# Staged input and late-weight loads in the first attention phase: split x semaphores, SP load schedule, merged bias semaphore

A Trainium2 kernel in raw Bass, reviewed for correctness before it was run.

## The reference

~~~python
import numpy as np
import jax
import jax.numpy as jnp
def _softmax(x, axis=-1):
    return jax.nn.softmax(x, axis=axis)
def _gelu(x):
    return jax.nn.gelu(x, approximate=True)
def _silu(x):
    return jax.nn.silu(x)
def _sigmoid(x):
    return jax.nn.sigmoid(x)
def _layernorm(x, axis=-1, eps=1e-05):
    m = jnp.mean(x, axis=axis, keepdims=True)
    v = jnp.var(x, axis=axis, keepdims=True)
    return (x - m) / jnp.sqrt(v + eps)
def _scatter_add(tgt, idx, src, axis=0):
    return tgt.at[idx].add(src)
def _segment_sum(src, seg, n):
    return jax.ops.segment_sum(src, seg, n)
kernel_name = 'mk_cond_seq_d2_seqx_r4_2fb039'
def setup_inputs(seed: int=0):
    np.random.seed(seed)
    _w = jnp.asarray
    def _rec_inputs():
        import jax
        import jax.numpy as jnp
        _rk = jax.random.key(seed)
        x = 7.22e-05 + 1 * jax.random.normal(jax.random.fold_in(_rk, 1), (32, 256, 256), jnp.float32)
        _lenS = 256 - jax.random.randint(jax.random.fold_in(_rk, 7), (32,), 0, max(1, 256 // 4) + 1, jnp.int32)
        _lenS2 = 256 - jax.random.randint(jax.random.fold_in(_rk, 8), (32,), 0, max(1, 256 // 4) + 1, jnp.int32)
        cond_1024 = 0.0061147 + 1.02565 * jax.random.normal(jax.random.fold_in(_rk, 11), (32, 256), jnp.float32)
        return (x, cond_1024)
    x, cond_1024 = _rec_inputs()
    def _L0_cond_setup():
        import jax, jax.numpy as jnp
        import numpy as np
        DIM = 256
        MLP_RATIO = 4
        EPS = 1e-06
        def rmsnorm(x, w):
            return x * jax.lax.rsqrt(jnp.mean(x * x, axis=-1, keepdims=True) + EPS) * w
        def film(x, cond, w, b):
            ss = cond @ w + b
            scale, shift = jnp.split(ss, 2, axis=-1)
            return x * (1.0 + scale[:, None, :]) + shift[:, None, :]
        key = jax.random.key(seed)
        ks = jax.random.split(key, 16)
        B, N, D = (4, 512, DIM)
        H = D * MLP_RATIO
        s = lambda fan_in: 1.0 / np.sqrt(fan_in)
        return {'x': jax.random.normal(ks[0], (B, N, D), jnp.float32), 'cond': jax.random.normal(ks[1], (B, D), jnp.float32), 'norm1_w': jnp.ones((D,), jnp.float32), 'film1_w': jax.random.normal(ks[2], (D, 2 * D), jnp.float32) * s(D), 'film1_b': jnp.zeros((2 * D,), jnp.float32), 'q_w': jax.random.normal(ks[3], (D, D), jnp.float32) * s(D), 'q_b': jnp.zeros((D,), jnp.float32), 'k_w': jax.random.normal(ks[4], (D, D), jnp.float32) * s(D), 'k_b': jnp.zeros((D,), jnp.float32), 'v_w': jax.random.normal(ks[5], (D, D), jnp.float32) * s(D), 'v_b': jnp.zeros((D,), jnp.float32), 'proj_w': jax.random.normal(ks[6], (D, D), jnp.float32) * s(D), 'proj_b': jnp.zeros((D,), jnp.float32), 'norm2_w': jnp.ones((D,), jnp.float32), 'film2_w': jax.random.normal(ks[7], (D, 2 * D), jnp.float32) * s(D), 'film2_b': jnp.zeros((2 * D,), jnp.float32), 'mlp_w1': jax.random.normal(ks[8], (D, H), jnp.float32) * s(D), 'mlp_b1': jnp.zeros((H,), jnp.float32), 'mlp_w2': jax.random.normal(ks[9], (H, D), jnp.float32) * s(H), 'mlp_b2': jnp.zeros((D,), jnp.float32)}
    _L0_cond_all = _L0_cond_setup()
    _L0_cond_in = {k: v for k, v in _L0_cond_all.items() if k in ('norm1_w', 'film1_w', 'film1_b', 'q_w', 'q_b', 'k_w', 'k_b', 'v_w', 'v_b', 'proj_w', 'proj_b', 'norm2_w', 'film2_w', 'film2_b', 'mlp_w1', 'mlp_b1', 'mlp_w2', 'mlp_b2')}
    del _L0_cond_all
    def _L1_cond_setup():
        import jax, jax.numpy as jnp
        import numpy as np
        EPS = 1e-06
        def _ln(x):
            m = jnp.mean(x, axis=-1, keepdims=True)
            v = jnp.mean(jnp.square(x - m), axis=-1, keepdims=True)
            return (x - m) * jax.lax.rsqrt(v + EPS)
        def _modulate(x, shift, scale):
            return x * (1.0 + scale[:, None]) + shift[:, None]
        key = jax.random.key(seed)
        B, S, H, NH = (8, 256, 256, 16)
        ks = jax.random.split(key, 12)
        s = lambda k, sh: jax.random.normal(k, sh, dtype=jnp.float32) * 0.02
        return {'x': jax.random.normal(ks[0], (B, S, H), dtype=jnp.float32), 'c': jax.random.normal(ks[1], (B, H), dtype=jnp.float32), 'w_ada': s(ks[2], (H, 6 * H)), 'b_ada': jnp.zeros((6 * H,), dtype=jnp.float32), 'w_qkv': s(ks[3], (H, 3 * H)), 'w_proj': s(ks[4], (H, H)), 'b_proj': jnp.zeros((H,), dtype=jnp.float32), 'w_mlp1': s(ks[5], (H, 4 * H)), 'b_mlp1': jnp.zeros((4 * H,), dtype=jnp.float32), 'w_mlp2': s(ks[6], (4 * H, H)), 'b_mlp2': jnp.zeros((H,), dtype=jnp.float32)}
    _L1_cond_all = _L1_cond_setup()
    _L1_cond_in = {k: v for k, v in _L1_cond_all.items() if k in ('w_ada', 'b_ada', 'w_qkv', 'w_proj', 'b_proj', 'w_mlp1', 'b_mlp1', 'w_mlp2', 'b_mlp2')}
    del _L1_cond_all
    return {'x': x, 'cond_1024': cond_1024, 'L0_cond_norm1_w': _L0_cond_in['norm1_w'], 'L0_cond_film1_w': _L0_cond_in['film1_w'], 'L0_cond_film1_b': _L0_cond_in['film1_b'], 'L0_cond_q_w': _L0_cond_in['q_w'], 'L0_cond_q_b': _L0_cond_in['q_b'], 'L0_cond_k_w': _L0_cond_in['k_w'], 'L0_cond_k_b': _L0_cond_in['k_b'], 'L0_cond_v_w': _L0_cond_in['v_w'], 'L0_cond_v_b': _L0_cond_in['v_b'], 'L0_cond_proj_w': _L0_cond_in['proj_w'], 'L0_cond_proj_b': _L0_cond_in['proj_b'], 'L0_cond_norm2_w': _L0_cond_in['norm2_w'], 'L0_cond_film2_w': _L0_cond_in['film2_w'], 'L0_cond_film2_b': _L0_cond_in['film2_b'], 'L0_cond_mlp_w1': _L0_cond_in['mlp_w1'], 'L0_cond_mlp_b1': _L0_cond_in['mlp_b1'], 'L0_cond_mlp_w2': _L0_cond_in['mlp_w2'], 'L0_cond_mlp_b2': _L0_cond_in['mlp_b2'], 'L1_cond_w_ada': _L1_cond_in['w_ada'], 'L1_cond_b_ada': _L1_cond_in['b_ada'], 'L1_cond_w_qkv': _L1_cond_in['w_qkv'], 'L1_cond_w_proj': _L1_cond_in['w_proj'], 'L1_cond_b_proj': _L1_cond_in['b_proj'], 'L1_cond_w_mlp1': _L1_cond_in['w_mlp1'], 'L1_cond_b_mlp1': _L1_cond_in['b_mlp1'], 'L1_cond_w_mlp2': _L1_cond_in['w_mlp2'], 'L1_cond_b_mlp2': _L1_cond_in['b_mlp2']}
def reference(x, cond_1024, L0_cond_norm1_w, L0_cond_film1_w, L0_cond_film1_b, L0_cond_q_w, L0_cond_q_b, L0_cond_k_w, L0_cond_k_b, L0_cond_v_w, L0_cond_v_b, L0_cond_proj_w, L0_cond_proj_b, L0_cond_norm2_w, L0_cond_film2_w, L0_cond_film2_b, L0_cond_mlp_w1, L0_cond_mlp_b1, L0_cond_mlp_w2, L0_cond_mlp_b2, L1_cond_w_ada, L1_cond_b_ada, L1_cond_w_qkv, L1_cond_w_proj, L1_cond_b_proj, L1_cond_w_mlp1, L1_cond_b_mlp1, L1_cond_w_mlp2, L1_cond_b_mlp2):
    import jax
    import jax.numpy as jnp
    def _L0_cond_ref(x, cond, norm1_w, film1_w, film1_b, q_w, q_b, k_w, k_b, v_w, v_b, proj_w, proj_b, norm2_w, film2_w, film2_b, mlp_w1, mlp_b1, mlp_w2, mlp_b2):
        import jax, jax.numpy as jnp
        import numpy as np
        DIM = 256
        MLP_RATIO = 4
        EPS = 1e-06
        def rmsnorm(x, w):
            return x * jax.lax.rsqrt(jnp.mean(x * x, axis=-1, keepdims=True) + EPS) * w
        def film(x, cond, w, b):
            ss = cond @ w + b
            scale, shift = jnp.split(ss, 2, axis=-1)
            return x * (1.0 + scale[:, None, :]) + shift[:, None, :]
        B, N, D = x.shape
        x_in = x
        h = film(rmsnorm(x, norm1_w), cond, film1_w, film1_b)
        Q = h @ q_w + q_b
        K = h @ k_w + k_b
        V = h @ v_w + v_b
        scores = jnp.einsum('bnd,bmd->bnm', Q, K) * D ** (-0.5)
        attn = jax.nn.softmax(scores, axis=-1)
        out = jnp.einsum('bnm,bmd->bnd', attn, V)
        x = x_in + (out @ proj_w + proj_b)
        x_in = x
        h = film(rmsnorm(x, norm2_w), cond, film2_w, film2_b)
        h = jax.nn.gelu(h @ mlp_w1 + mlp_b1, approximate=False) @ mlp_w2 + mlp_b2
        return x_in + h
    def _L1_cond_ref(x, c, w_ada, b_ada, w_qkv, w_proj, b_proj, w_mlp1, b_mlp1, w_mlp2, b_mlp2):
        import jax, jax.numpy as jnp
        import numpy as np
        EPS = 1e-06
        def _ln(x):
            m = jnp.mean(x, axis=-1, keepdims=True)
            v = jnp.mean(jnp.square(x - m), axis=-1, keepdims=True)
            return (x - m) * jax.lax.rsqrt(v + EPS)
        def _modulate(x, shift, scale):
            return x * (1.0 + scale[:, None]) + shift[:, None]
        B, S, H = x.shape
        NH = 16
        CH = H // NH
        cmod = jax.nn.silu(c) @ w_ada + b_ada
        shift_msa, scale_msa, gate_msa, shift_mlp, scale_mlp, gate_mlp = jnp.split(cmod, 6, axis=-1)
        x_mod = _modulate(_ln(x), shift_msa, scale_msa)
        qkv = x_mod @ w_qkv
        k, q, v = jnp.split(qkv, 3, axis=-1)
        k = k.reshape(B, S, NH, CH)
        q = q.reshape(B, S, NH, CH)
        v = v.reshape(B, S, NH, CH)
        q = q / CH
        w = jnp.einsum('bqhc,bkhc->bhqk', q, k).astype(jnp.float32)
        w = jax.nn.softmax(w, axis=-1)
        y = jnp.einsum('bhqk,bkhc->bqhc', w, v).reshape(B, S, H)
        attn_x = y @ w_proj + b_proj
        x = x + gate_msa[:, None] * attn_x
        x_mod2 = _modulate(_ln(x), shift_mlp, scale_mlp)
        h = jax.nn.gelu(x_mod2 @ w_mlp1 + b_mlp1)
        mlp_x = h @ w_mlp2 + b_mlp2
        x = x + gate_mlp[:, None] * mlp_x
        return x
    x = _L0_cond_ref(x, cond_1024, L0_cond_norm1_w, L0_cond_film1_w, L0_cond_film1_b, L0_cond_q_w, L0_cond_q_b, L0_cond_k_w, L0_cond_k_b, L0_cond_v_w, L0_cond_v_b, L0_cond_proj_w, L0_cond_proj_b, L0_cond_norm2_w, L0_cond_film2_w, L0_cond_film2_b, L0_cond_mlp_w1, L0_cond_mlp_b1, L0_cond_mlp_w2, L0_cond_mlp_b2)
    x = _L1_cond_ref(x, cond_1024, L1_cond_w_ada, L1_cond_b_ada, L1_cond_w_qkv, L1_cond_w_proj, L1_cond_b_proj, L1_cond_w_mlp1, L1_cond_b_mlp1, L1_cond_w_mlp2, L1_cond_b_mlp2)
    return x
_drawn_inputs = setup_inputs
def setup_inputs(seed=0):
    import zlib
    import numpy as np
    out = dict(_drawn_inputs(seed))
    spreads = {'L0_cond_norm1_w': (1.0, 0.2),
     'L0_cond_film1_b': (0.0, 0.1),
     'L0_cond_q_b': (0.0, 0.348),
     'L0_cond_k_b': (0.0, 2.0),
     'L0_cond_v_b': (0.0, 0.1),
     'L0_cond_proj_b': (0.0, 0.1),
     'L0_cond_norm2_w': (1.0, 0.2),
     'L0_cond_film2_b': (0.0, 0.1),
     'L0_cond_mlp_b1': (0.0, 0.1),
     'L0_cond_mlp_b2': (0.0, 0.1),
     'L1_cond_b_ada': (0.0, 0.8),
     'L1_cond_b_proj': (0.0, 0.723),
     'L1_cond_b_mlp1': (0.0, 0.8),
     'L1_cond_b_mlp2': (0.0, 0.788)}
    factors = {'L1_cond_w_ada': 2.84,
     'L1_cond_w_qkv': 6.452,
     'L1_cond_w_proj': 6.412,
     'L1_cond_w_mlp1': 4.553,
     'L1_cond_w_mlp2': 4.214}
    for name, (base, spread) in spreads.items():
        noise = np.random.default_rng([zlib.crc32(name.encode()), seed]).standard_normal(out[name].shape)
        drawn = base * np.exp(spread * noise) if base else spread * noise
        out[name] = jnp.asarray(drawn.astype(out[name].dtype))
    for name, factor in factors.items():
        out[name] = (out[name] * factor).astype(out[name].dtype)
    return out
~~~

## The kernel before

This version passed the check below.

Parts that the change does not touch are left out, as marked.

~~~python
from contextlib import ExitStack
import concourse.bass as bass
from concourse import mybir
from concourse.alu_op_type import AluOpType as ALU
F32 = mybir.dt.float32
F32R = mybir.dt.float32r
ACT = mybir.ActivationFunctionType
AX = mybir.AxisListType.X
P = 128
EPS = 1e-6
UNROLL = 2
PEEL = 10
X_FIRST = 4
class Seq:
    def __init__(self, reg, off):
        self.reg, self.off = reg, off
    def back(self, n):
        return Seq(self.reg, self.off - n)
    @property
    def par(self):
        return self.off % UNROLL
    @property
# ... lines 23 to 31 left out
class Event:
    def __init__(self, sem, per, base=0):
        self.sem, self.per, self.base = sem, per, base
    def by(self, instruction):
        instruction.then_inc(self.sem, 1)
    def wait(self, eng, seq, k=None):
        k = self.per if k is None else k
        if seq.reg is not None or seq.off * self.per + k > 0:
            eng.wait_ge(self.sem, seq.num * self.per + self.base + k)
def run_pipeline(eng, n_seq, max_skew, iteration, first=0, tail=0):
    for i in range(first, PEEL):
# ... lines 43 to 51 left out
def build(nc, a, out, mod_dram):
    NB, S, D = a["x"].shape
    TH, KT = S // P, D // P
    HID = a["L0_cond_mlp_w1"].shape[1]
    HT = HID // P
    NH, CH = 16, D // 16
    assert TH == 2 and KT == 2 and HT == 8 and NB % UNROLL == 0
    root, semaphores, events = ExitStack(), ExitStack(), {}
    def allocator(stack, prefix):
        def sb(name, shape, dt=F32):
            return stack.enter_context(nc.sbuf_tensor(prefix + name, shape, dt))
        def ps(name, shape, dt=F32):
            return stack.enter_context(nc.psum_tensor(prefix + name, shape, dt))
        def sem(name):
            return semaphores.enter_context(nc.semaphore(prefix + name))
        def event(name, per=1):
# ... lines 68 to 71 left out
            else:
                events[name] = Event(semaphores.enter_context(nc.semaphore("e_" + name)), per)
            return events[name]
        return sb, ps, sem, event
    with semaphores, root:
# ... lines 77 to 89 left out
        FIRST, SECOND, LAST = Seq(None, 0), Seq(None, 1), Seq(None, NB - 1)
        class Weight:
# ... lines 92 to 101 left out
            def place_raw(self, sb):
                self.raw = sb("raw_" + self.name, [P, self.t * self.N])
            def load(self, eng):
                eng.dma_start(self.raw[:, :].rearrange("p (t n) -> p t n", t=self.t),
                              self.view.rearrange("(t p) n -> p t n", p=P)).then_inc(self.s_in, 16)
# ... lines 107 to 130 left out
        def mm3(eng, out_ap, pairs, start=True, stop=True, skip=False):
            last = None
            n = len(pairs)
            for i, ((a_hi, a_lo), (b_hi, b_lo)) in enumerate(pairs):
                for k, (l, r) in enumerate(((a_lo, b_hi), (a_hi, b_lo), (a_hi, b_hi))):
                    last = eng.matmul(out_ap, l, r, start=start and i == 0 and k == 0,
                                      stop=stop and i == n - 1 and k == 2, skip_group_check=skip)
            return last
        SLOTS, MAX_SKEW = 16, 5
        def schedule(early, *tables):
            tasks = [(t + early, n) for table in tables for n, t in table.items()]
            assert all(0 <= t < SLOTS * PEEL or t >= SLOTS * NB for t, _ in tasks)
            return [(int(t // SLOTS), n) for t, n in sorted(tasks, key=lambda task: task[0] % SLOTS)]
        def run_tasks(eng, order, tasks, before=lambda name, b: None, once=(), first=0, taken=()):
            def it(i):
                for k, name in order:
                    b = i.back(k)
                    if b.reg is None and (name, b.off) in taken:
                        continue
                    if b.exists(NB) and (name not in once or i.reg is None and i.off == k):
                        before(name, b)
                        tasks[name](b)
# ... lines 153 to 165 left out
        class Norm:
# ... lines 167 to 170 left out
                n = buffers.name
                self.e_mv = event(n + "mv")
                self.e_msq = event("msq") if rms else None
                self.e_var = event(n + "var")
                self.e_rstd = event(n + "rstd")
                self.e_xhat = event(n + "xhat")
                self.e_xc = event(n + "xc") if centred else None
                self.e_T = event(n + "T")
                self.e_hi = event(n + "hhi")
                self.e_lo = event(n + "hlo")
            def stats(self, eng, b, x_in=None):
                if x_in is not None:
                    s, dmas = x_in[2 if b.reg is not None or b.off >= X_FIRST else 1 if b.off else 0]
                    eng.wait_ge(s, 16 * dmas)
                mv = self.mv[:, :].rearrange("p (h c) -> p h c", c=2)
                self.e_rstd.wait(eng, b.back(1))
                self.e_xhat.wait(eng, b.back(1))
                for h in range(TH):
                    eng.bn_stats(self.stat[:, 6 * h:6 * h + 6], x_at(b)[:, h])
                eng.drain()
                for h in range(TH):
                    ins = eng.bn_aggr(self.mv[:, 2 * h:2 * h + 2], self.stat[:, 6 * h:6 * h + 6])
                self.e_mv.by(ins)
                self.e_mv.wait(eng, b)
                if self.rms:
# ... lines 196 to 266 left out
        def phase_l0_attention(mlp, start):
            with ExitStack() as st:
                sb, ps, sem, event = allocator(st, "A_")
                bT, bQ, _, bV, bS, bPT, bR, pmod = banks
                scale0a, shift0a, shift0m = (sb(n, [P, KT * NB]) for n in ("scale0a", "shift0a", "shift0m"))
                scl = float(D) ** -0.5
                biasq = sb("biasq", [P, KT * NB])
                m_hi, m_lo = sb("m_hi", [P, KT * D], F32R), sb("m_lo", [P, KT * D], F32R)
                vp_hi, vp_lo = sb("vp_hi", [P, KT * D], F32R), sb("vp_lo", [P, KT * D], F32R)
                condT, actT = sb("condT", [P, KT * NB]), sb("actT", [P, KT * NB])
                w_film2, w_ada = sb("w_film2", [P, KT * 2 * D]), sb("w_ada", [P, KT * 6 * D])
                b_film2, b_ada, n2 = sb("b_film2", [P, 4]), sb("b_ada", [P, 12]), sb("n2", [P, KT])
                b_gate = sb("b_gate", [NB, 2 * D])
                s_f2, s_ada, s_late, s_mod, s_gate, s_fix2 = (sem(n) for n in ("f2", "ada", "late", "mod", "gate", "fix2"))
                X_REST = 4
                x_in = ((sem("x_0"), 1), (sem("x_first"), 1), (sem("x_rest"), X_REST))
                def load_x(eng, first, n, s):
                    xd = a["x"].rearrange("b (h p) n -> p (b h) n", p=P)
                    xs = xres[:, :].rearrange("p (t n) -> p t n", n=D)
                    c = slice(first * TH, (first + n) * TH)
                    eng.dma_start(xs[:, c], xd[:, c]).then_inc(s, 16)
                def modulation(eng, w, width, cols, rhs, bank, slot):
                    for c in cols:
                        for t in range(KT):
                            m = eng.matmul(bank[:, slot * NB:(slot + 1) * NB],
                                           w[:, t * width + c * P:t * width + (c + 1) * P],
                                           rhs[:, t * NB:(t + 1) * NB], start=t == 0, stop=t == KT - 1)
                        slot += 1
                    return m
                def add_bias(eng, bank, slot, dst, b, lo, norm_w):
                    for t in range(KT):
                        src, o = bank[:, (slot + t) * NB:(slot + t + 1) * NB], dst[:, t * NB:(t + 1) * NB]
                        if norm_w is None:
                            ins = eng.tensor_scalar(o, src, b[:, lo + t:lo + t + 1], None, ALU.add)
                        else:
                            ins = eng.tensor_scalar(o, src, b[:, lo + t:lo + t + 1], norm_w[:, t:t + 1], ALU.add, ALU.mult)
                    return ins
                w_m, w_vp = sb("w_m", [P, KT * D]), sb("w_vp", [P, KT * D])
                cond, orow = sb("cond", [NB, D]), sb("orow", [NB, D])
                w_film1, b_film1, n1 = sb("w_film1", [P, KT * 2 * D]), sb("b_film1", [P, 4]), sb("n1", [P, KT])
                bcol = [sb(n, [P, KT]) for n in ("bq", "bv")]
                s_cond, s_f1, s_b1, s_id, s_T, s_cT, s_fix = (
                    sem(n) for n in ("cond", "f1", "b1", "id", "T", "cT", "fix"))
                s_s0 = sem("s0")
                s_b, s_mm, s_vp, s_vT, s_vpm, s_cp, s_orow = (sem(n) for n in ("b", "mm", "vp", "vT", "vpm", "cp", "orow"))
                s_kT, s_lows = sem("kT"), sem("lows")
                s_qk, s_m, s_bq = (sem(n) for n in ("qk", "m", "bq"))
                w_q, w_k, w_v, w_p = (start.w[n] for n in "qkvp")
                w_qT, w_kT, w_vT = (start.wT[n] for n in "qkv")
                esig, biasj, biaso = start.esig, start.biasj, start.biaso
                p_x, pT, pm, psh, pf1, pc, pqT, pkT = banks
                pbq, pvp, prow = pc, pqT, pkT
                def start_sync(eng):
                    def load(w, v, s):
                        eng.dma_start(w[:, :].rearrange("p (t n) -> p t n", t=KT),
                                      v.rearrange("(t p) n -> p t n", p=P)).then_inc(s, 16)
                    eng.dma_start(cond[:, :], a["cond_1024"]).then_inc(s_cond, 16)
                    load(w_q, a["L0_cond_q_w"], s_qk)
                    load(w_k, a["L0_cond_k_w"], s_qk)
                    load(w_film1, a["L0_cond_film1_w"], s_f1)
                    load_x(eng, 0, 1, x_in[0][0])
                    load(w_v, a["L0_cond_v_w"], s_vp)
                    load(w_p, a["L0_cond_proj_w"], s_vp)
                    load_x(eng, 1, X_FIRST - 1, x_in[1][0])
                    n = (NB - X_FIRST) // X_REST
                    for c in range(X_REST):
                        load_x(eng, X_FIRST + c * n, n, x_in[2][0])
                    load(w_film2, a["L0_cond_film2_w"], s_f2)
                    load(w_ada, a["L1_cond_w_ada"], s_ada)
                    with nc.allow_non_contiguous_dma(reason="bias vectors, one element per partition"):
                        for t, v in ((b_film2, a["L0_cond_film2_b"]), (b_ada, a["L1_cond_b_ada"]),
                                     (n2, a["L0_cond_norm2_w"])):
                            eng.dma_start(t[:, :], v.rearrange("(t p) -> p t", p=P)).then_inc(s_late, 16)
                    for g, lo in enumerate((2 * D, 5 * D)):
                        eng.dma_start(b_gate[:, g * D:(g + 1) * D],
                                      a["L1_cond_b_ada"][lo:lo + D].partition_broadcast(NB)).then_inc(s_late, 16)
                    eng.wait_ge(s_orow, 2)
                    eng.dma_start(mod_dram[2, :, 0:D], orow[:, :]).then_inc(s_orow, 16)
                    eng.wait_ge(s_orow, 2 + 16)
                def start_gpsimd(eng):
                    eng.memset(neghalf[:, :], -0.5)
                    eng.memset(ident[:, :], 0.0).then_inc(s_id, 1)
                    eng.wait_ge(s_id, 1)
                    eng.affine_select(out=ident[:, :], in_=ident[:, :], compare_op=ALU.not_equal, fill=1.0,
                                      base=0, pattern=[[-1, P]], channel_multiplier=1).then_inc(s_id, 1)
                    with nc.allow_non_contiguous_dma(reason="bias vectors, one element per partition"):
                        for t, v, s in [(b_film1, a["L0_cond_film1_b"], s_b1), (n1, a["L0_cond_norm1_w"], s_b1)] + [
                                (t, a[f"L0_cond_{k}_b"], s_b) for t, k in zip(bcol, "qv")]:
                            eng.dma_start(t[:, :], v.rearrange("(t p) -> p t", p=P)).then_inc(s, 16)
                    eng.dma_start(orow[:, :], a["L0_cond_proj_b"].partition_broadcast(NB)).then_inc(s_b, 16)
                    norm.root(eng, FIRST)
                    norm.root(eng, SECOND)
                def start_scalar(eng):
                    eng.wait_ge(s_cT, 1)
                    eng.activation(esig[:, :], condT[:, :], ACT.Exp, scale=-1.0).then_inc(s_cT, 1)
                    eng.wait_ge(s_kT, 1)
                    eng.activation(w_kT[:, :], pkT[:, :], ACT.Copy).then_inc(s_kT, 1)
                    norm.normalize(eng, FIRST)
                    eng.wait_ge(s_s0, 1)
                    norm.evac_hi(eng, FIRST)
                    eng.wait_ge(s_m, 2)
# ... lines 368 to 371 left out
                def start_tensor(eng):
                    eng.wait_ge(s_cond, 16)
                    eng.wait_ge(s_id, 2)
                    for t in range(KT):
                        m = eng.transpose(pc[:, t * NB:(t + 1) * NB], cond[:, t * P:(t + 1) * P], ident[0:NB, 0:NB])
                    m.then_inc(s_T, 1)
                    def transpose_w(w, bank):
                        for c in range(KT):
# ... lines 380 to 391 left out
                    transpose_w(w_q, pqT).then_inc(s_vT, 1)
                    eng.wait_ge(s_f1, 16)
                    eng.wait_ge(s_cT, 1)
                    modulation(eng, w_film1, 2 * D, range(4), condT, pf1, 0).then_inc(s_T, 1)
                    eng.wait_ge(s_kT, 2)
                    eng.wait_ge(s_cp, 1)
# ... lines 398 to 407 left out
                    product(pvp, w_vT, w_p).then_inc(s_vpm, 1)
                    eng.wait_ge(s_bq, 3)
                    for k in range(KT):
                        ins = eng.matmul(prow[0:NB, 0:D], biaso[:, k * NB:(k + 1) * NB], w_p[:, k * D:(k + 1) * D],
                                         start=k == 0, stop=k == KT - 1)
                    ins.then_inc(s_orow, 1)
                def start_vector(eng):
                    eng.wait_ge(s_T, 1)
                    eng.tensor_copy(condT[:, :], pc[:, 0:KT * NB]).then_inc(s_cT, 1)
                    norm.stats(eng, FIRST, x_in)
                    eng.wait_ge(s_vT, 1)
                    eng.tensor_copy(w_qT[:, :], pqT[:, :]).then_inc(s_cp, 1)
                    eng.wait_ge(s_b1, 32)
                    eng.tensor_scalar(b_film1[:, 0:2], b_film1[:, 0:2], 1.0, None, ALU.add).then_inc(s_fix, 1)
                    eng.wait_ge(s_fix, 1)
                    eng.wait_ge(s_T, 2)
                    add_bias(eng, pf1, 0, scale0a, b_film1, 0, n1)
                    add_bias(eng, pf1, 2, shift0a, b_film1, 2, None).then_inc(s_s0, 1)
                    eng.wait_ge(s_m, 1)
                    eng.tensor_scalar(w_m[:, :], pm[:, :], scl, None, ALU.mult).then_inc(s_m, 1)
                    eng.wait_ge(s_b, 16 * 3)
                    eng.wait_ge(s_mm, 1)
                    for t in range(KT):
                        ins = eng.tensor_scalar(biasj[:, t * NB:(t + 1) * NB], psh[:, t * NB:(t + 1) * NB],
                                                bcol[0][:, t:t + 1], None, ALU.add)
                    ins.then_inc(s_bq, 1)
                    norm.evac_lo(eng, FIRST)
                    eng.wait_ge(s_m, 3)
                    eng.tensor_tensor(m_lo[:, :], w_m[:, :], m_hi[:, :].bitcast(F32), ALU.subtract).then_inc(s_lows, 1)
                    eng.wait_ge(s_vT, 2)
                    eng.tensor_copy(w_vT[:, :], pT[:, :]).then_inc(s_vpm, 1)
                    eng.wait_ge(s_mm, 2)
                    for t in range(KT):
                        c = (KT + t) * NB
                        ins = eng.tensor_scalar(biaso[:, t * NB:(t + 1) * NB], psh[:, c:c + NB], bcol[1][:, t:t + 1], None, ALU.add)
                    ins.then_inc(s_bq, 1)
                    eng.wait_ge(s_bq, 3)
                    eng.tensor_scalar(biasq[:, :], pbq[:, 0:KT * NB], scl, None, ALU.mult).then_inc(s_lows, 1)
                    norm.stats(eng, SECOND, x_in)
                    eng.wait_ge(s_vpm, 2)
                    eng.tensor_copy(w_vp[:, :], pvp[:, :]).then_inc(s_cp, 1)
# ... lines 449 to 451 left out
                    eng.tensor_tensor(orow[:, :], prow[0:NB, 0:D], orow[:, :], ALU.add).then_inc(s_orow, 1)
                    eng.wait_ge(s_cT, 2)
                    eng.tensor_scalar(esig[:, :], esig[:, :], 1.0, None, ALU.add).then_inc(s_fix, 1)
                    eng.wait_ge(s_fix, 2)
                    eng.reciprocal(actT[:, :], esig[:, :]).then_inc(s_fix, 1)
                    eng.wait_ge(s_fix, 3)
                    eng.tensor_tensor(actT[:, :], actT[:, :], condT[:, :], ALU.mult).then_inc(s_fix, 1)
                def film2_products(eng):
                    eng.wait_ge(s_f2, 16)
                    eng.wait_ge(s_orow, 2)
                    modulation(eng, w_film2, 2 * D, range(4), condT, pmod, 0)
                def ada_products(eng, cols, slot):
                    eng.wait_ge(s_ada, 16)
                    eng.wait_ge(s_fix, 4)
                    modulation(eng, w_ada, 6 * D, cols, actT, pmod, slot).then_inc(s_mod, 1)
                def gate_products(eng):
                    eng.wait_ge(s_fix2, 4)
                    for g, lo in enumerate((2 * D, 5 * D)):
                        for t in range(KT):
                            m = eng.matmul(pmod[0:NB, g * D:(g + 1) * D], actT[:, t * NB:(t + 1) * NB],
                                           w_ada[:, t * 6 * D + lo:t * 6 * D + lo + D], start=t == 0, stop=t == KT - 1)
                    m.then_inc(s_gate, 1)
                def gate_sums(eng):
                    eng.wait_ge(s_gate, 1)
                    eng.tensor_tensor(gates, pmod[0:NB, :], b_gate[:, :], ALU.add).then_inc(s_gate, 1)
                def mlp_shift(eng):
                    eng.wait_ge(s_gate, 2)
                    mlp.shift_products(eng, pmod, 0, shift0m)
                LATE_PE = {"film2": 54, "ada0": 70, "ada1": 86, "gates": 16 * 5 + 14, "mlp shift": 16 * 6 + 15}
                LATE_DVE = {"modulation": 16 * 5 + 8, "gate sums": 16 * 6 + 8, "mlp bias": 16 * 7 + 8} | {
                    f"w1 lo{n}": 16 * (6 + n) + 13.5 for n in range(4)}
                LATE_ACT = {f"w1 hi{n}": 16 * (5 + n) + 12 for n in range(4)} | {f"w2 hi{n}": 16 * (5 + n) + 15 for n in range(4)}
                LATE_POOL = {f"w2 lo{n}": 16 * (6 + n) + 7 for n in range(4)}
                LATE_SP = {"late loads": 64}
                NEXT_PE = {"B T": 541}
                NEXT_ACT = {"B hi": 546}
                NEXT_DVE = {"B stats": 523, "B xhat": 536.5, "B lo": 547}
                NEXT_POOL = {"B root": 527}
                def late_modulation(eng):
                    eng.wait_ge(s_late, 16 * 5)
                    for b, lo in ((b_film2, 0), (b_ada, 2), (b_ada, 8)):
                        eng.tensor_scalar(b[:, lo:lo + 2], b[:, lo:lo + 2], 1.0, None, ALU.add).then_inc(s_fix2, 1)
                    eng.wait_ge(s_fix2, 3)
                    eng.wait_ge(s_mod, 2)
                    for slot, (dst, b, lo, norm_w) in enumerate((
                            (scale0m, b_film2, 0, n2), (shift0m, b_film2, 2, None),
                            (shift1a, b_ada, 0, None), (scale1a, b_ada, 2, None),
                            (shift1m, b_ada, 6, None), (scale1m, b_ada, 8, None))):
                        ins = add_bias(eng, pmod, 2 * slot, dst, b, lo, norm_w)
                    ins.then_inc(s_fix2, 1)
# ... lines 502 to 509 left out
                orow_bc = [sb(f"orow_bc{u}", [P, D]) for u in range(UNROLL)]
                s_row = [sem(f"row{u}") for u in range(UNROLL)]
                STARTED = [(n, 0) for n in ("stats", "root", "xhat", "T", "hi_h", "lo_h")] + [
                    (n, 1) for n in ("stats", "root", "xhat")]
# ... lines 514 to 520 left out
                T_PE = {"T": 22, "S": 39, "AV": 58, "q": 30, "v": 33, "pT": 52.5}
                T_ACT = {"xhat": 9.5, "hi_h": 23.5, "hi_q": 33.5, "hi_v": 37, "exp": 45, "hi_p": 54.5}
                T_DVE = {"stats": 0.5, "lo_h": 25.5, "lo_q": 35.5, "lo_v": 38, "max": 43.5, "lo_p": 55, "res": 62}
                T_POOL = {"root": 3, "xb": 50}
                T_SP = {"row": 30}
                EARLY = 0
                def tensor(eng):
                    def q_proj(b):
                        if b.reg is None and b.off == 0:
                            eng.wait_ge(s_lows, 1)
                        norm.e_lo.wait(eng, b)
# ... lines 532 to 537 left out
                    def v_proj(b):
                        if b.reg is None and b.off == 0:
                            eng.wait_ge(s_lows, 3)
                        norm.e_lo.wait(eng, b)
# ... lines 542 to 585 left out
                def scalar(eng):
                    def hi_q(b):
                        if b.reg is None and b.off == 0:
                            eng.wait_ge(s_lows, 2)
                        e_q.wait(eng, b)
                        e_s.wait(eng, b.back(1))
                        for t in range(KT):
                            c = slice(t * S, (t + 1) * S)
                            ins = eng.activation(q_hi[:, c], bQ[:, c], ACT.Identity, bias=per_seq(biasq, t, b))
                        e_hi["q"].by(ins)
                    def hi_plain(b, name, bk, dst, e_in, buffers):
# ... lines 597 to 599 left out
                    def exp(b):
# ... lines 601 to 603 left out
                        for h in range(TH):
                            ins = eng.activation(probs[b.par][:, h * S:(h + 1) * S], bS[:, h * S:(h + 1) * S], ACT.Exp,
                                                 bias=negmax[:, h:h + 1], accum_out=psums[b.par][:, h:h + 1])
                        e_exp.by(ins)
                    start_scalar(eng)
                    late = {f"w{w + 1} hi{n}": lambda b, w=w, n=n: mlp.w[w].emit_hi(eng, n, 4) for w in range(2) for n in range(4)}
                    run_tasks(eng, schedule(EARLY, T_ACT, LATE_ACT, NEXT_ACT), late | {
                        "B hi": lambda b: heads["B"].norm.evac_hi(eng, b),
                        "xhat": lambda b: norm.normalize(eng, b), "hi_h": lambda b: norm.evac_hi(eng, b),
                        "hi_q": hi_q,
                        "hi_v": lambda b: hi_plain(b, "v", bV, v_hi[b.par], e_v, UNROLL), "exp": exp,
                        "hi_p": lambda b: hi_plain(b, "p", bPT, pT_hi, e_pT, 1)}, once=LATE_ACT | NEXT_ACT, taken=STARTED)
                def vector(eng):
                    def low_q(b):
# ... lines 618 to 643 left out
                    start_vector(eng)
                    late = {f"w1 lo{n}": lambda b, n=n: mlp.w[0].emit_lo(eng, n, 4, 1) for n in range(4)}
                    run_tasks(eng, schedule(EARLY, T_DVE, LATE_DVE, NEXT_DVE), late | {
                        "B stats": lambda b: heads["B"].norm.stats(eng, b),
                        "B xhat": lambda b: heads["B"].norm.normalize(eng, b),
                        "B lo": lambda b: heads["B"].norm.evac_lo(eng, b),
                        "modulation": lambda b: late_modulation(eng), "gate sums": lambda b: gate_sums(eng),
                        "mlp bias": lambda b: mlp.add_biases(eng, pmod, 0),
                        "stats": lambda b: norm.stats(eng, b, x_in), "lo_h": lambda b: norm.evac_lo(eng, b),
                        "lo_q": low_q,
                        "lo_v": lambda b: lo_plain(b, "v", bV, v_hi[b.par], v_lo[b.par]), "max": maximum,
                        "lo_p": lambda b: lo_plain(b, "p", bPT, pT_hi, pT_lo), "res": residual},
                              once=LATE_DVE | NEXT_DVE, taken=STARTED)
                def gpsimd(eng):
                    def add_bias(b):
# ... lines 659 to 663 left out
                        e_xb.by(ins)
                    start_gpsimd(eng)
                    late = {f"w2 lo{n}": lambda b, n=n: mlp.w[1].emit_lo(eng, n, 4) for n in range(4)}
                    run_tasks(eng, schedule(EARLY, T_POOL, LATE_POOL, NEXT_POOL), late | {
                        "B root": lambda b: heads["B"].norm.root(eng, b), "root": lambda b: norm.root(eng, b), "xb": add_bias},
                              once=LATE_POOL | NEXT_POOL, taken=STARTED)
                def sync(eng):
                    rd = mod_dram[2].rearrange("(j u) n -> j u n", u=UNROLL)
                    def load_row(b):
                        e_xb.wait(eng, b.back(UNROLL))
                        eng.dma_start(orow_bc[b.par][:, :], rd[b.pair, b.par, 0:D].partition_broadcast(P))\
                           .then_inc(s_row[b.par], 16)
                    def late_loads(b):
                        e_res.wait(eng, FIRST)
                        for w in mlp.w:
                            w.load(eng)
                        mlp.load_biases(eng)
                    start_sync(eng)
                    run_tasks(eng, schedule(EARLY, T_SP, LATE_SP), {
                        "row": load_row, "late loads": late_loads}, once=LATE_SP)
                phase = Phase(tensor, scalar, vector, gpsimd, sync)
                phase.e_res = e_res
                return phase
        class Mlp:
            def __init__(self, layer, sb, sem):
                n1, n2, c1, c2 = (("L1_cond_w_mlp1", "L1_cond_w_mlp2", "L1_cond_b_mlp1", "L1_cond_b_mlp2") if layer else
                                  ("L0_cond_mlp_w1", "L0_cond_mlp_w2", "L0_cond_mlp_b1", "L0_cond_mlp_b2"))
                self.layer = layer
                self.w = [Weight(sb, sem, "w1", a[n1])]
                self.b1, self.b2 = a[c1], a[c2]
                self.bias1, self.bcol = sb("bias1", [P, HT * NB]), sb("bcol", [P, HT])
                self.s_b, self.s_mm = sem("b"), sem("mm")
                if layer:
                    self.s_g = sem("g")
                else:
                    self.bias2 = sb("bias2", [P, D])
            def load_biases(self, eng):
                with nc.allow_non_contiguous_dma(reason="bias vectors, one element per partition"):
                    eng.dma_start(self.bcol[:, :], self.b1.rearrange("(t p) -> p t", p=P)).then_inc(self.s_b, 16)
                dst = self.b2row if self.layer else self.bias2
                eng.dma_start(dst[:, :], self.b2.partition_broadcast(NB if self.layer else P)).then_inc(self.s_b, 16)
            def shift_products(self, eng, psum, col, shift):
                w = self.w[0]
# ... lines 707 to 710 left out
            def add_biases(self, eng, psum, col):
                eng.wait_ge(self.s_b, 32)
                eng.wait_ge(self.w[0].s_read, 1)
                for t in range(HT):
                    ins = eng.tensor_scalar(self.bias1[:, t * NB:(t + 1) * NB], psum[:, col + t * NB:col + (t + 1) * NB],
                                            self.bcol[:, t:t + 1], None, ALU.add)
                ins.then_inc(self.s_mm, 1)
        def phase_mlp(mlp, prep, prev):
            l1 = mlp.layer == 1
            with ExitStack() as st:
# ... lines 721 to 740 left out
                if l1:
                    s_gin = prev.s_gin
                    s_out = [sem(f"out{u}") for u in range(UNROLL)]
                norm = Norm(mlp_norm, event, not l1, scale1m if l1 else scale0m, tbank, (e_mm1, 4))
                func = ACT.Gelu_apprx_tanh if l1 else ACT.Gelu
                START, TAIL = (2, 0) if l1 else (1, 4)
                def up(eng, b, u):
                    if not b.exists(NB):
                        return
                    if u == 0:
# ... lines 751 to 756 left out
                def down(eng, b, u):
                    if not b.exists(NB):
                        return
                    if l1 and b.reg is None and b.off == 0:
                        eng.wait_ge(w2.s_lo, u + 1)
                        if u == 0:
# ... lines 763 to 798 left out
                def load_gates(eng, f):
                    gd = mod_dram[1].rearrange("(j u) n -> j u n", u=UNROLL)
                    e_res.wait(eng, f.back(UNROLL))
                    eng.dma_start(gbc[f.par][:, :], gd[f.pair, f.par].partition_broadcast(P)).then_inc(s_gin[f.par], 16)
                def tensor(eng):
                    def it(i):
# ... lines 805 to 928 left out
        class L1Prep:
# ... lines 930 to 953 left out
            def sync(self, eng):
# ... lines 955 to 959 left out
                self.w["proj"].load(eng)
                eng.dma_start(self.brow[:, :], a["L1_cond_b_proj"].partition_broadcast(NB)).then_inc(self.s_b, 16)
                self.mlp.load_biases(eng)
                for n in "qk":
# ... lines 964 to 1007 left out
            def vector(self, eng, i):
# ... lines 1009 to 1030 left out
                if i == 5:
                    eng.wait_ge(self.s_b, 16)
                    eng.wait_ge(self.w["proj"].s_read, 1)
                    eng.tensor_tensor(self.brow[:, :], self.psum[0:NB, self.PROJ_COL:self.PROJ_COL + D], self.brow[:, :], ALU.add)\
# ... lines 1035 to 1039 left out
                if i == 6:
                    self.mlp.add_biases(eng, self.psum, self.MLP_COL)
                    m = self.mlp
                    eng.wait_ge(m.s_b, 32)
                    eng.tensor_tensor(m.b2row[:, :], gates[:, D:2 * D], m.b2row[:, :], ALU.mult).then_inc(m.s_g, 1)
            def gpsimd(self, eng, i):
# ... lines 1046 to 1052 left out
        def phase_l1_attention(prep, prev):
            with ExitStack() as st:
# ... lines 1055 to 1057 left out
                NT = NH // 2
                HALF = P // 2
                SLOT_ROWS, ROW_MAX, MAX_STEP = 4, 3, 32
                assert NH * CH == D and SLOT_ROWS * CH == HALF
                Q_SLOTS, K_SLOTS = ("hi", "hi", "lo"), ("lo", "hi", "hi")
                Q_DMAS, K_DMAS = 1 + len(Q_SLOTS), len(K_SLOTS)
# ... lines 1064 to 1068 left out
                NP = 4
# ... lines 1070 to 1094 left out
                PAIRS = range(NT)
                T_PE = {"T": 0.39, "q": 5.79, "k": 9.20, "S0": 19.86, "S1": 23.32, "S2": 24.33, "S3": 25.58, "S4": 28.26,
# ... lines 1097 to 1100 left out
                T_ACT = {"hi_h": 0.00, "hi_q": 6.62, "hi_k": 9.42, "mc0": 27.12, "vout": 27.97, "exp0": 32.35,
                         "exp1": 32.97, "mc1": 34.51, "exp2": 34.98, "exp3": 39.01, "exp4": 41.38, "Y0": 41.93,
                         "exp5": 42.32, "exp6": 44.20, "exp7": 45.99, "Y1": 48.47, "hi_y": 56.55}
                T_DVE = {"stats": 1.05, "lo_h": 13.37, "lo_q": 18.31, "lo_k": 22.52, "max0": 30.35, "max1": 32.44,
                         "max2": 33.51, "max3": 34.55, "ms0": 34.96, "max4": 37.07, "max5": 38.54, "max6": 39.74,
                         "max7": 42.63, "ms1": 45.97, "nY1a": 55.02, "nY1b": 63.94, "out": 71.75}
                T_POOL = {"root": 3.15, "xhat": 4.34, "xb": 61.10, "lo_y": 63.29, "res": 71.57}
                T_SP = {"z0": 16.62, "q0": 21.01, "k0": 26.15, "z1": 27.99, "q1": 31.05, "k1": 31.54, "md0": 41.86,
                        "md1": 47.33, "gates": 56.36}
                NEXT_PE = {"D T": 525.95, "D up0": 538, "D up1": 540, "D T1": 541, "D up2": 547.6, "D up3": 548,
                           "D down0": 549.5, "D down1": 550.5, "D down2": 555}
                NEXT_ACT = {"D hi": 525.98, "D w2 hi0": 535.1, "D w2 hi1": 536.1, "D w2 hi2": 537.1, "D w2 hi3": 540,
                            "D hi1": 540.3, "D gelu0": 542.1, "D gelu1": 542.2, "D gelu2": 544.6, "D gelu3": 546}
                NEXT_DVE = {"D stats": 516, "D xhat": 521, "D lo": 535, "D stats1": 535.01, "D xhat1": 538.7, "D lo1": 543.99,
                            "D split0": 552, "D split1": 553, "D split2": 560.1, "D split3": 560.2}
                NEXT_POOL = {"D root": 517, "D w2 lo0": 543.4, "D w2 lo1": 543.5, "D root1": 535, "D w2 lo2": 543.8,
                             "D w2 lo3": 543.9, "D xb": 560}
                NEXT_SP = {"D w2": 532, "D gates": 553, "D gates1": 554}
                BANK = {"T": 2, "q": 2, "k": 1, "v": 2, "M0": 0, "M1": 0, "Y1a": 0, "Y1b": 1, "Y2": 0, "PR": 1}
# ... lines 1120 to 1151 left out
                def hi_bias(eng, b, name, bank=None):
# ... lines 1153 to 1155 left out
                    if not prev_b.before_first():
                        for w in range(2):
                            eng.wait_ge(landed[w][prev_b.par], (prev_b.pair + 1) * dmas * 16)
                    done[name].wait(eng, b)
                    for t in range(KT):
# ... lines 1161 to 1233 left out
                TAKEN = [(n, 0) for n in ("lo_q", "lo_k", "z0", "z1", "q0", "q1", "k0", "k1")] + [
# ... lines 1235 to 1530 left out
        def on_the_right(stack, prefix):
            def sb(name, shape, dt=F32):
                return stack.enter_context(nc.sbuf_tensor(prefix + name, shape, dt, side="right"))
# ... lines 1534 to 1575 left out
def kernel(**inputs):
# ... lines 1577 to 1581 left out
    for name, value in inputs.items():
        v = np.ascontiguousarray(value)
        arrays[f"in_{name}"] = v
        aps[name] = nc.dram_tensor(f"in_{name}", v.shape, mybir.dt.from_np(v.dtype), kind="ExternalInput").ap()
    out = nc.dram_tensor("out", aps["x"].shape, F32, kind="ExternalOutput").ap()
    nb, _, d = aps["x"].shape
    mod_dram = nc.dram_tensor("mod_rows", [3, nb, 2 * d], F32, kind="Internal").ap()
# ... lines 1589 to 1592 left out
~~~

## The change

The sync queue used to issue every x chunk and all the FiLM-2 and adaLN weights and biases before the phase's pipeline started. Now only x for sequences 0 to 10 is loaded up front. The other three x chunks, `w_film2`, `w_ada` and their biases become one-time tasks spread over the peeled iterations of the SP schedule, so that early traffic stays on what the first sequences need. `stats` picks one of four x semaphores by sequence number, and the small startup biases share the single semaphore `s_b`.

~~~diff
--- before.py
+++ after.py
@@ -179,9 +179,9 @@
                 self.e_hi = event(n + "hhi")
                 self.e_lo = event(n + "hlo")
             def stats(self, eng, b, x_in=None):
                 if x_in is not None:
-                    s, dmas = x_in[2 if b.reg is not None or b.off >= X_FIRST else 1 if b.off else 0]
+                    s, dmas = x_in[3 if b.reg is not None or b.off >= PEEL else 2 if b.off >= X_FIRST else 1 if b.off else 0]
                     eng.wait_ge(s, 16 * dmas)
                 mv = self.mv[:, :].rearrange("p (h c) -> p h c", c=2)
                 self.e_rstd.wait(eng, b.back(1))
                 self.e_xhat.wait(eng, b.back(1))
@@ -278,9 +278,11 @@
                 b_film2, b_ada, n2 = sb("b_film2", [P, 4]), sb("b_ada", [P, 12]), sb("n2", [P, KT])
                 b_gate = sb("b_gate", [NB, 2 * D])
                 s_f2, s_ada, s_late, s_mod, s_gate, s_fix2 = (sem(n) for n in ("f2", "ada", "late", "mod", "gate", "fix2"))
                 X_REST = 4
-                x_in = ((sem("x_0"), 1), (sem("x_first"), 1), (sem("x_rest"), X_REST))
+                x_in = ((sem("x_0"), 1), (sem("x_first"), 1), (sem("x_next"), 1), (sem("x_rest"), X_REST - 1))
+                X_CHUNK = (NB - X_FIRST) // X_REST
+                assert X_FIRST + X_CHUNK >= PEEL
                 def load_x(eng, first, n, s):
                     xd = a["x"].rearrange("b (h p) n -> p (b h) n", p=P)
                     xs = xres[:, :].rearrange("p (t n) -> p t n", n=D)
                     c = slice(first * TH, (first + n) * TH)
@@ -304,10 +306,10 @@
                 w_m, w_vp = sb("w_m", [P, KT * D]), sb("w_vp", [P, KT * D])
                 cond, orow = sb("cond", [NB, D]), sb("orow", [NB, D])
                 w_film1, b_film1, n1 = sb("w_film1", [P, KT * 2 * D]), sb("b_film1", [P, 4]), sb("n1", [P, KT])
                 bcol = [sb(n, [P, KT]) for n in ("bq", "bv")]
-                s_cond, s_f1, s_b1, s_id, s_T, s_cT, s_fix = (
-                    sem(n) for n in ("cond", "f1", "b1", "id", "T", "cT", "fix"))
+                s_cond, s_f1, s_id, s_T, s_cT, s_fix = (
+                    sem(n) for n in ("cond", "f1", "id", "T", "cT", "fix"))
                 s_s0 = sem("s0")
                 s_b, s_mm, s_vp, s_vT, s_vpm, s_cp, s_orow = (sem(n) for n in ("b", "mm", "vp", "vT", "vpm", "cp", "orow"))
                 s_kT, s_lows = sem("kT"), sem("lows")
                 s_qk, s_m, s_bq = (sem(n) for n in ("qk", "m", "bq"))
@@ -328,19 +330,9 @@
                     load(w_v, a["L0_cond_v_w"], s_vp)
                     load(w_p, a["L0_cond_proj_w"], s_vp)
                     load_x(eng, 1, X_FIRST - 1, x_in[1][0])
                     n = (NB - X_FIRST) // X_REST
-                    for c in range(X_REST):
-                        load_x(eng, X_FIRST + c * n, n, x_in[2][0])
-                    load(w_film2, a["L0_cond_film2_w"], s_f2)
-                    load(w_ada, a["L1_cond_w_ada"], s_ada)
-                    with nc.allow_non_contiguous_dma(reason="bias vectors, one element per partition"):
-                        for t, v in ((b_film2, a["L0_cond_film2_b"]), (b_ada, a["L1_cond_b_ada"]),
-                                     (n2, a["L0_cond_norm2_w"])):
-                            eng.dma_start(t[:, :], v.rearrange("(t p) -> p t", p=P)).then_inc(s_late, 16)
-                    for g, lo in enumerate((2 * D, 5 * D)):
-                        eng.dma_start(b_gate[:, g * D:(g + 1) * D],
-                                      a["L1_cond_b_ada"][lo:lo + D].partition_broadcast(NB)).then_inc(s_late, 16)
+                    load_x(eng, X_FIRST, X_CHUNK, x_in[2][0])
                     eng.wait_ge(s_orow, 2)
                     eng.dma_start(mod_dram[2, :, 0:D], orow[:, :]).then_inc(s_orow, 16)
                     eng.wait_ge(s_orow, 2 + 16)
                 def start_gpsimd(eng):
@@ -349,11 +341,11 @@
                     eng.wait_ge(s_id, 1)
                     eng.affine_select(out=ident[:, :], in_=ident[:, :], compare_op=ALU.not_equal, fill=1.0,
                                       base=0, pattern=[[-1, P]], channel_multiplier=1).then_inc(s_id, 1)
                     with nc.allow_non_contiguous_dma(reason="bias vectors, one element per partition"):
-                        for t, v, s in [(b_film1, a["L0_cond_film1_b"], s_b1), (n1, a["L0_cond_norm1_w"], s_b1)] + [
-                                (t, a[f"L0_cond_{k}_b"], s_b) for t, k in zip(bcol, "qv")]:
-                            eng.dma_start(t[:, :], v.rearrange("(t p) -> p t", p=P)).then_inc(s, 16)
+                        for t, v in [(b_film1, a["L0_cond_film1_b"]), (n1, a["L0_cond_norm1_w"])] + [
+                                (t, a[f"L0_cond_{k}_b"]) for t, k in zip(bcol, "qv")]:
+                            eng.dma_start(t[:, :], v.rearrange("(t p) -> p t", p=P)).then_inc(s_b, 16)
                     eng.dma_start(orow[:, :], a["L0_cond_proj_b"].partition_broadcast(NB)).then_inc(s_b, 16)
                     norm.root(eng, FIRST)
                     norm.root(eng, SECOND)
                 def start_scalar(eng):
@@ -416,17 +408,16 @@
                     eng.tensor_copy(condT[:, :], pc[:, 0:KT * NB]).then_inc(s_cT, 1)
                     norm.stats(eng, FIRST, x_in)
                     eng.wait_ge(s_vT, 1)
                     eng.tensor_copy(w_qT[:, :], pqT[:, :]).then_inc(s_cp, 1)
-                    eng.wait_ge(s_b1, 32)
+                    eng.wait_ge(s_b, 16 * 5)
                     eng.tensor_scalar(b_film1[:, 0:2], b_film1[:, 0:2], 1.0, None, ALU.add).then_inc(s_fix, 1)
                     eng.wait_ge(s_fix, 1)
                     eng.wait_ge(s_T, 2)
                     add_bias(eng, pf1, 0, scale0a, b_film1, 0, n1)
                     add_bias(eng, pf1, 2, shift0a, b_film1, 2, None).then_inc(s_s0, 1)
                     eng.wait_ge(s_m, 1)
                     eng.tensor_scalar(w_m[:, :], pm[:, :], scl, None, ALU.mult).then_inc(s_m, 1)
-                    eng.wait_ge(s_b, 16 * 3)
                     eng.wait_ge(s_mm, 1)
                     for t in range(KT):
                         ins = eng.tensor_scalar(biasj[:, t * NB:(t + 1) * NB], psh[:, t * NB:(t + 1) * NB],
                                                 bcol[0][:, t:t + 1], None, ALU.add)
@@ -481,9 +472,9 @@
                 LATE_DVE = {"modulation": 16 * 5 + 8, "gate sums": 16 * 6 + 8, "mlp bias": 16 * 7 + 8} | {
                     f"w1 lo{n}": 16 * (6 + n) + 13.5 for n in range(4)}
                 LATE_ACT = {f"w1 hi{n}": 16 * (5 + n) + 12 for n in range(4)} | {f"w2 hi{n}": 16 * (5 + n) + 15 for n in range(4)}
                 LATE_POOL = {f"w2 lo{n}": 16 * (6 + n) + 7 for n in range(4)}
-                LATE_SP = {"late loads": 64}
+                LATE_SP = {"x1": 8, "film2": 20, "ada": 34, "x2": 50, "late loads": 66, "x3": 82}
                 NEXT_PE = {"B T": 541}
                 NEXT_ACT = {"B hi": 546}
                 NEXT_DVE = {"B stats": 523, "B xhat": 536.5, "B lo": 547}
                 NEXT_POOL = {"B root": 527}
@@ -672,16 +663,33 @@
                     def load_row(b):
                         e_xb.wait(eng, b.back(UNROLL))
                         eng.dma_start(orow_bc[b.par][:, :], rd[b.pair, b.par, 0:D].partition_broadcast(P))\
                            .then_inc(s_row[b.par], 16)
+                    def load(w, v, s):
+                        eng.dma_start(w[:, :].rearrange("p (t n) -> p t n", t=KT),
+                                      v.rearrange("(t p) n -> p t n", p=P)).then_inc(s, 16)
+                    def load_film2(b):
+                        load(w_film2, a["L0_cond_film2_w"], s_f2)
+                        with nc.allow_non_contiguous_dma(reason="bias vectors, one element per partition"):
+                            for t, v in ((b_film2, a["L0_cond_film2_b"]), (n2, a["L0_cond_norm2_w"])):
+                                eng.dma_start(t[:, :], v.rearrange("(t p) -> p t", p=P)).then_inc(s_late, 16)
+                    def load_ada(b):
+                        load(w_ada, a["L1_cond_w_ada"], s_ada)
+                        with nc.allow_non_contiguous_dma(reason="bias vectors, one element per partition"):
+                            eng.dma_start(b_ada[:, :], a["L1_cond_b_ada"].rearrange("(t p) -> p t", p=P)).then_inc(s_late, 16)
+                        for g, lo in enumerate((2 * D, 5 * D)):
+                            eng.dma_start(b_gate[:, g * D:(g + 1) * D],
+                                          a["L1_cond_b_ada"][lo:lo + D].partition_broadcast(NB)).then_inc(s_late, 16)
                     def late_loads(b):
                         e_res.wait(eng, FIRST)
                         for w in mlp.w:
                             w.load(eng)
                         mlp.load_biases(eng)
                     start_sync(eng)
                     run_tasks(eng, schedule(EARLY, T_SP, LATE_SP), {
-                        "row": load_row, "late loads": late_loads}, once=LATE_SP)
+                        "row": load_row, "film2": load_film2, "ada": load_ada, "late loads": late_loads} | {
+                            f"x{c}": lambda b, c=c: load_x(eng, X_FIRST + c * X_CHUNK, X_CHUNK, x_in[3][0])
+                            for c in range(1, X_REST)}, once=LATE_SP)
                 phase = Phase(tensor, scalar, vector, gpsimd, sync)
                 phase.e_res = e_res
                 return phase
         class Mlp:
~~~

## The check

The check is the build for the chip, then a run in the instruction-level simulator with its race detector on. The run must end, and the outputs must be finite and agree with the reference within bounds. The ways it can end:

A. it passes
B. a data race: two accesses to the same memory (SBUF, PSUM or DRAM) that nothing orders, a PSUM bank conflict among them
C. a semaphore race: a wait that different increments can meet, or an increment or clear that is not ordered with a wait and can change what the wait sees
D. deadlock or hang: instructions wait on each other for ever, whether the build finds the cycle, the simulator stops, or the run times out
E. NaN or inf turns up in an output or on the way
F. wrong values: finite, but they differ from the reference by more than the check allows
G. a read of memory that was never written or still holds another tile's data, or an access out of bounds
H. the build refuses the kernel: no space, an operand or instruction that the hardware rules do not allow, or a check of the builder such as low-precision accumulation
I. the chip stops the program with an error

## The review, before the run

**x chunks against their waits.** With NB = 32, `X_CHUNK` = 28 // 4 = 7.
- The startup code loads 0, 1–3 and 4–10. Tasks x1, x2 and x3 load 11–17, 18–24 and 25–31. Together they cover 32 with no gap or overlap.
- `stats` has offset k = 0 (`"stats": 0.5`), so peeled trips use off 0..9 and loop trips start at 10.
- Off 4..9 waits `x_next` ≥ 16, which is one DMA. From 10 on it waits `x_rest` ≥ 48, which is three DMAs and the full total, so no partial count is ever waited on.
- Sequence 10 sits in the `x_next` chunk but waits only on `x_rest`. Vector already waited `x_next` at sequence 4, and its program order carries that. `assert X_FIRST + X_CHUNK >= PEEL` is 11 ≥ 10.
- In the visible code only `stats` takes `x_in`. The other readers of x should follow through the norm events.

**SP order and deadlock.** This is the riskiest part, because loads now sit behind waits.
- t // 16 gives x1 at i=0, film2 at 1, ada at 2, x2 at 3, late loads at 4 and x3 at 5. Each is in `once`, runs with b.off = 0, and so is issued exactly once.
- `row` has k=1 and slot 14, so it comes last in each trip.
- Everything follows `wait_ge(s_orow, 2)`. Those two increments come from the startup code on PE and Vector. It needs cond, q/k/v/p, film1, x_0 and x_first, all issued before that wait.
- film2 and ada meet no further blocking wait on another engine's work: rows 0 and 1 call `e_xb.wait` on sequences −2 and −1, which emits nothing. PE needs `s_f2` at i=3 (54) and `s_ada` at i=4 (70).
- x2 at i=3 precedes row 2's wait on xb(0).
- x3 follows xb(0), `e_res` of FIRST and xb(1). Those come from Pool i=3, Vector i=3 and Pool i=4. None of them needs sequence 10, whose `stats` is the first to need x3. No cycle.
- Late loads stay at i=4 behind `e_res.wait(eng, FIRST)` and before that trip's row, as before, so the guard on the raw weight area is unchanged.

**s_late.** film2 adds two DMAs (`b_film2`, `n2`). ada adds three (`b_ada` and two `b_gate` halves). That makes 80, and `late_modulation` waits 16 * 5. `gate_sums` reads `b_gate` later on the same engine.

**s_b.** Pool issues `b_film1`, `n1`, two `bcol` and `orow`: five DMAs, 80 in total. Vector waits `16 * 5` before its first use, the in-place `b_film1` update, and its program order then covers `bcol`, `n1` and `orow`. Pool issues all five before `norm.root(eng, FIRST)`, so moving the wait earlier closes no cycle. No visible line still names `s_b1`, and no visible line waits on a partial `s_b`. An omitted line that did so would be the only route to a NameError or a semaphore race. The three omitted lines in `start_vector` fit the `vp_lo` step and a wait on `s_orow`.

**Buffers.** `w_film2`, `w_ada` and the biases keep their own allocations. They were previously written at startup with no guard, so nothing else can be occupying them early. Delaying the writes adds no overlap, and every reader waits on the full count.

**Build.** One semaphore goes and one is added. SBUF use is unchanged. The lambdas bind `c=c`, and `load` is defined inside `sync`. The leftover `n = ...` is harmless. All new t values are below 160, so the schedule assert holds.

**Numerics.** No arithmetic changes.

**Least trust:** x3 queued behind `e_res` and two `e_xb` waits while `stats` at sequence 10 needs it. The count above leaves about five trips of slack.

A 91%, B 2%, C 2%, D 2%, E 0.5%, F 0.5%, G 1%, H 1%, I 0%.

Forecast: A.

## The result

The version passed the check. It also gave the right result on a Trainium2 chip.

## Why

No run with a part left out is shown, so the reasons below come from the printed code. The pass agrees with them.

**Startup on SP.** The new SP tasks all sit behind `eng.wait_ge(s_orow, 2)`. In code order SP first issues cond, q, k, film1, x_0, v, p, x_first and the 4–10 chunk, and only then waits. The two increments come from the last matmul of `start_tensor` and from the `orow` sum in `start_vector`. Ahead of that sum Vector runs `norm.stats(eng, SECOND, x_in)`, which waits on x_first. A slip would be to defer x_first too. Vector would wait for a load behind SP's wait, and SP for an increment behind Vector's wait (not run).

**film2 before the late loads.** PE's film2 task has time 54 (trip 3, slot 6), and AV has 58, so AV of sequence 0 is in trip 3, slot 10. PE therefore waits on `s_f2` before AV of sequence 0. That attention product should feed the residual whose event `late_loads` waits for with `e_res.wait(eng, FIRST)`. SP issues film2 at time 20, in trip 1, and reaches late loads at time 66, in trip 4. If film2 had been placed after late loads, PE would wait on `s_f2` ahead of AV while SP waited on `e_res` ahead of the film2 load, a closed cycle (not run).

**x3 before sequence 10.** x3 has time 82, so SP issues it in trip 5. Before it SP has passed row 2 (xb of sequence 0), `e_res` of sequence 0 and row 3 (xb of sequence 1). By their times those events are due in Pool trip 3, Vector trip 3 and Pool trip 4. The first wait that needs x3 is `stats` of sequence 10, in trip 10.

**Splitting the x semaphore.** Sequences 4–9 wait for 16 on `x_next`, fed by one DMA. Sequences from 10 on wait for 48 on `x_rest`, fed by three, so each wait takes the full total. The DMA page of the Trainium skill says that when DMAs in flight share a semaphore, a partial count can be met before the intended one has landed. A wait for 16 or 32 on `x_rest` would have been open to that fault. Had all four chunks stayed on one semaphore with a wait for 64, sequence 4 would have waited for x3. Whether that only stalls or locks depends on lines left out.

Sequence 10 lies in the 4–10 chunk but waits only on `x_rest`. Vector already passed `x_next` at sequence 4. `assert X_FIRST + X_CHUNK >= PEEL` gives 11 ≥ 10. With a smaller chunk, a peeled sequence could have read a chunk that its wait does not cover.

**Bias semaphores.** Pool posts five DMAs on `s_b`: `b_film1`, `n1`, two `bcol`, and `orow`. Vector waits for `16 * 5` before the first use, so dropping the later `16 * 3` wait loses no ordering. Keeping the old 32 on the merged semaphore would have let increments from any of the five loads meet it. On `s_late`, film2 posts two and ada three, which equals the `16 * 5` in `late_modulation`.

**Not settled.** The other readers of x, the body of `run_pipeline`, PE's `run_tasks` call, the body of AV and the waits inside `xb` are left out above. That they run in the order of the printed tables and follow the right events rests on the passing run with its race detector.

## On a chip

A simulator pass leaves open how the deferred loads land in real time on the chip, since the DMA page of the Trainium skill says that DMAs on one queue are not ordered by it and only the full semaphore count shows that data has landed. The code waits for full counts in every visible wait on the loads that the change moves or merges, and the chip gave the right result. Whether the staging saves time is not shown.

## The review in hindsight

The review was right, and the deciding step was to turn each time into a trip and slot and follow SP's waits in order: "x3 follows xb(0), `e_res` of FIRST and xb(1)". Together with the counts 16, 48, 80 and 80, that closed both deadlock and semaphore race on the visible lines.

One omission concerns film2. The review gave least trust to x3, which has about five trips of slack. For film2 it says "PE needs `s_f2` at i=3 (54)", but does not note that this wait stands before AV of sequence 0 on PE. That AV should lie on the path to the `e_res` event that holds up late loads. The film2 placement is two trips ahead of its wait, where x3 has about five. The review's statement that film2 meets no further blocking wait on another engine's work still covers it, so the forecast did not suffer.

## What to carry to other kernels

When loads move from startup into a scheduled queue, list every wait that now precedes each load on its issuing engine, and check that none of those waits depends on work behind the load's own reader. Include program order on the reader's engine, since a wait for a late weight can stand before work that an earlier sequence needs. When semaphores are split or merged, recount the DMAs on each and require every wait to take the full total of the DMAs that can have been issued on that semaphore before the increments it counts have landed; the DMA page of the Trainium skill gives the reason.
